# A change to a kernel

A Trainium2 kernel in raw Bass. Each change is traced through the code before it is run; then its result is given, and at the end why.

## The inputs

From the reference program:

~~~python
kernel_name = 'mk_audio_tower_d1_tok_audfeat512_r4_aff45f'
~~~

The reference program's inputs, by name, type and shape:

~~~text
x: float32 [32, 256, 64]
L0_tok_W: float32 [128, 320]
L0_tok_b: float32 [128]
L0_tok_gamma: float32 [128]
L0_tok_beta: float32 [128]
L0_attn_qkv_w: float32 [128, 384]
L0_attn_qkv_b: float32 [384]
L0_attn_rpb: float32 [16, 25]
L0_attn_proj_w: float32 [128, 128]
L0_attn_proj_b: float32 [128]
L0_ffn_Wg: float32 [128, 8]
L0_ffn_bg: float32 [8]
L0_ffn_W1: float32 [8, 128, 512]
L0_ffn_b1: float32 [8, 512]
L0_ffn_W2: float32 [8, 512, 128]
L0_ffn_b2: float32 [8, 128]
~~~

## The kernel

This version passes the check below. Parts that the changes do not touch are left out, as marked.

~~~python
import concourse.bass as bass
from concourse import mybir
from concourse.alu_op_type import AluOpType as ALU
from contextlib import ExitStack
F32 = mybir.dt.float32
F16 = mybir.dt.float16
I32 = mybir.dt.int32
ACT = mybir.ActivationFunctionType
AX = mybir.AxisListType
B, S, D = 32, 256, 64
TAPS = 5
L = S - TAPS + 1
C = 128
NTOK = B * L
HEADS, HD = 16, 8
KS = 13
HALF = KS // 2
NE, FF = 8, 512
FC = FF // C
EPS = 1e-5
QSCALE = float(HD) ** -0.5
CB = 2
CT = CB * L
NC = B // CB
TT = 126
TPC = CT // TT
NT = NC * TPC
SUB = 63
NG = CT // SUB
JA = 8
JB = KS - JA
SPB = L // SUB
LP = L + 2 * HALF
JS = SUB + 1
TOP = 2
BLK = 384
SPT = BLK // 128
NB = (TOP * NTOK + NE * (BLK - 1)) // BLK
REGION = NTOK + BLK
META = 4
ROW = C + META
MAXB = -(-NTOK // BLK)
WBUF = 2
XSCALE = 64.0
WSCALE = 64.0
HSCALE = 16.0
PSCALE = 16384.0
ROWS = {0: 0, SPB: 1, SPB - 1: 2, 2 * SPB - 1: 3}
for _g in range(NG):
    if _g not in ROWS:
        ROWS[_g] = len(ROWS)
GROUP = {r: g for g, r in ROWS.items()}
def view(t, parts, offset, *dims, part0=0):
    row = 1
    for n in t.shape[1:]:
        row *= n
    return bass.AP(tensor=t[:].tensor, offset=offset + part0 * row, ap=[[row, parts], *[list(d) for d in dims]])
def tower(nc, x, tok_W, tok_b, tok_gamma, tok_beta, qkv_w, qkv_b, rpb, proj_w, proj_b,
          Wg, bg, W1, b1, W2, b2, out):
    ctx = ExitStack()
    with ctx:
        def sb(name, shape, dt=F32):
            return ctx.enter_context(nc.sbuf_tensor(name, shape, dt))
        def sem(name):
            return ctx.enter_context(nc.semaphore(name))
# ... lines 66 to 69 left out
        head_expand = sb("head_expand", [128, NG, 128], F16)
        rel_bias = sb("rel_bias", [128, 2 * KS - 1])
        bias = sb("bias", [128, KS, SUB])
        w_nat = sb("w_nat", [C, TAPS * D])
        qkv_sb = sb("qkv_sb", [C, 3 * C])
# ... lines 75 to 84 left out
        before = sb("before", [TT, TT], F16)
# ... lines 86 to 88 left out
        result_row = sb("result_row", [TT, TOP, NT], I32)
        pad = sb("pad", [128, SPT, ROW])
        chan = sb("chan", [C, NTOK])
        tokens = sb("tokens", [TT + 1, NT, C])
        ids = [sb(f"ids{i}", [128, SPT], I32) for i in range(4)]
        ln_stats = sb("ln_stats", [TT, NT, 6])
        ln_a = sb("ln_a", [TT, NT])
        ln_b = sb("ln_b", [TT, NT])
        ln_c = sb("ln_c", [TT, NT])
        rstd = sb("rstd", [TT, NT])
        nmr = sb("nmr", [TT, NT])
        bn_st = sb("bn_st", [C, NC, 6])
        bn_mv = sb("bn_mv", [C, 2])
        bn_w = sb("bn_w", [C, 4])
        xn = [sb(f"xn{i}", [TT, TPC, C]) for i in range(2)]
        xnT = [sb(f"xnT{i}", [C, CT]) for i in range(2)]
        k = [sb(f"k{i}", [C, CB * LP]) for i in range(2)]
        v = [sb(f"v{i}", [C, CB * LP]) for i in range(2)]
        qk = [sb(f"qk{i}", [C, KS, CT]) for i in range(2)]
        xin = [view(qk[1], 128, i * 8 * D, [2 * D, 4], [1, 2 * D]) for i in range(4)]
        w_tap = view(qk[1], 128, 32 * D + 2 * CB * S, [C, 3], [1, C])
        w_tap_hi, w_tap_lo = (view(qk[1], 128, 32 * D + 2 * CB * S + 3 * C + h * 3 * C // 2, [1, 3 * C // 2]
                                   ).bitcast(F16).rearrange("p (a o) -> p a o", a=3) for h in range(2))
        xT_hi, xT_lo = ([view(qk[1], 128, 32 * D + (2 * h + i) * CB * S // 2, [1, CB * S // 2]).bitcast(F16)
                         for i in range(2)] for h in range(2))
        pv = chan
        w1_sb = view(qk[0], C, FC * CT, [FF, NE], [1, FF])
        w2_sb = view(qk[1], C, FC * CT, [FF, NE], [C, FC], [1, C])
        mx = sb("mx", [128, SUB])
        sm = sb("sm", [128, SUB])
        ln_sm = sb("ln_sm", [128, SUB])
        rs = sb("rs", [128, SUB])
        p_hi = sb("p_hi", [128, KS, SUB], F16)
        p_lo = sb("p_lo", [128, KS, SUB], F16)
        gxT = sb("gxT", [C, CT])
        zc = [gxT, sb("zc1", [C, CT]), view(k[1], C, 0, [1, CT]), view(v[1], C, 0, [1, CT])]
        gst = [sb(f"gst{i}", [TT, TPC, 6]) for i in range(2)]
        gmv = [sb(f"gmv{i}", [TT, TPC, 2]) for i in range(2)]
# ... lines 127 to 165 left out
        NW = NE * FF
        halves0 = view(qk[0], C, 0, [1, 3 * NW // 2]).bitcast(F16)
        halves1 = view(qk[1], C, 0, [1, NW // 2]).bitcast(F16)
        w1_hi, w1_lo, w2_hi, w2_lo = (h.rearrange("c (e f) -> c e f", e=NE) for h in (
            halves0[:, 0:NW], halves0[:, NW:2 * NW], halves0[:, 2 * NW:3 * NW], halves1))
# ... lines 171 to 173 left out
        FB = FC * BLK
# ... lines 175 to 177 left out
        ys = [view(pool_mem, 128, 4 * SPT * ROW + 2 * BLK + i * SPT * C, [C, SPT], [1, C]) for i in range(2)]
        comb = [view(qk[1], TT, NW // 2 + i * TOP * TPC * C, [TPC * C, TOP], [1, TPC * C]) for i in range(4)]
        slots = nc.dram_tensor("slots", (NE * REGION + BLK, ROW), F32, kind="Internal").ap()
        results = nc.dram_tensor("results", (TOP * NTOK, C), F32, kind="Internal").ap()
        w_halves = nc.dram_tensor("w_halves", (4, C, NE, FF), F16, kind="Internal").ap()
        banks = ctx.enter_context(nc.psum_tensor("banks", [128, 8 * 512], F32))
        bank = [banks[:, 512 * i:512 * i + 512] for i in range(8)]
        def by_key(first, parts=128):
            return view(banks, parts, 512 * first, [JS, KS], [1, SUB])
        s_par = sem("s_par")
        s_w = sem("s_w")
# ... lines 189 to 203 left out
        s_bn = sem("s_bn")
        s_bnsq = sem("s_bnsq")
        s_zc = sem("s_zc")
        s_zT = sem("s_zT")
        s_tok = sem("s_tok")
        s_lnst = sem("s_lnst")
        s_ln = sem("s_ln")
        s_lnsq = sem("s_lnsq")
        s_xn = sem("s_xn")
        s_xnTp = sem("s_xnTp")
        s_xnT = sem("s_xnT")
        s_qp = sem("s_qp")
        s_kp = sem("s_kp")
        s_vp = sem("s_vp")
        s_q = sem("s_q")
        s_k = sem("s_k")
        s_v = sem("s_v")
        s_qk = sem("s_qk")
        s_score = sem("s_score")
        s_sc = sem("s_sc")
        s_exp = sem("s_exp")
        s_ln_sm = sem("s_ln_sm")
        s_rs = sem("s_rs")
        s_hi = sem("s_hi")
        s_px = sem("s_px")
        s_pv = sem("s_pv")
        s_add = sem("s_add")
        s_proj = sem("s_proj")
        s_res = sem("s_res")
        s_g = sem("s_g")
        s_gexp = sem("s_gexp")
        s_gconst = sem("s_gconst")
        s_vecs = sem("s_vecs")
        s_cols = sem("s_cols")
        s_gstat = sem("s_gstat")
        s_gln = sem("s_gln")
        s_grstd = sem("s_grstd")
# ... lines 241 to 283 left out
        def wait(eng, semaphore, value):
            if isinstance(value, int) and value <= 0:
                return
            eng.wait_ge(semaphore, value)
        def valid(c):
            return not isinstance(c, int) or 0 <= c < NC
        def over_chunks(body):
            for c in range(-4, NC + 2):
                body(c, c % 2, lambda d: 0 <= c + d < NC)
        def over_blocks(engine, body):
            def fixed(b):
                body(b, b % 8, lambda d: 0 <= b + d < NB)
            rounds = (NB - 7) // 8
            last = 4 + 8 * rounds
            for b in range(-3, 4):
                fixed(b)
            with engine.Fori(0, rounds) as p:
                for u in range(8):
                    body(8 * p + 4 + u, (4 + u) % 8, lambda d: True)
            for b in range(last, NB + 3):
                fixed(b)
        def sent(b, par):
            return 8 * SPT * (b - par) + 16 * SPT
        def wait_alone(eng, semaphore, value):
            wait(eng, semaphore, value)
            if not isinstance(value, int):
                eng.sem_inc(s_passed, 1)
        def pad_regions(engine, experts):
            for e in experts:
                row = engine.value_load(tab_pad[0:1, e:e + 1], min_val=0, max_val=NE * REGION - BLK)
                engine.dma_start(slots[bass.ds(row, BLK), :].rearrange("(k p) c -> p k c", p=128), pad[:, :, :]
                                 ).then_inc(s_pads, 16)
        def earlier_sent(eng, g):
            if g >= 4:
                eng.wait_ge(s_scat[g % 4], ROUTES * (g // 4))
        def tile_rows(t, c):
            return t[0:TT, bass.ds(c * TPC, TPC), :]
        def chan_cols(c):
            return chan[:, bass.ds(c * CT, CT)]
        x_flat = x.rearrange("b s d -> (b s) d")
        out_flat = out.rearrange("b t c -> (b t) c")
        N_PAR = 5
        N_GCONST = 25
        TABLE = 15
        RANKS = 320
        GS = 16
        SLS = 6
        ROUTES = 16 * TOP * TPC
        ACT_HI = (1, 2)
        ADDS = 3 * CB
        SUMS = (0, 1, 8, 9, 12)
        SMS = 5
        LN_FIRST = 4 * TPC
        LN_STEPS = 7
        N_BIAS = NG
        @block.sync
        def _(sp):
            def load_x(c, buf, tiles=4):
                sp.dma_start(xin[buf][:, 0:tiles, :],
                             bass.AP(tensor=x.tensor, offset=c * CB * S * D, ap=[[D, 128], [128 * D, tiles], [1, 2 * D]])
                             ).then_inc(s_xin[buf], 16)
            sp.dma_start(w_nat[:, :], tok_W).then_inc(s_w, 16)
# ... lines 346 to 360 left out
            def load_weight(i):
                e, buf = i // 2, i % WBUF
                wait(sp, s_wlo, i - WBUF + 1)
                if i % 2:
                    sp.dma_start(wst[buf].rearrange("p (i c) -> p i c", i=FC),
                                 bass.AP(tensor=W2.tensor, offset=e * C * FF, ap=[[C, C], [C * C, FC], [1, C]])
                                 ).then_inc(s_wld[buf], 16)
                else:
                    sp.dma_start(wst[buf], bass.AP(tensor=W1.tensor, offset=e * C * FF, ap=[[FF, C], [1, FF]])
                                 ).then_inc(s_wld[buf], 16)
            def store_weight(i):
                e, buf = i // 2, i % WBUF
                sp.wait_ge(s_wlo, i + 1)
                for j, part in enumerate((wst_hi[buf], wst_lo[buf])):
                    sp.dma_start(bass.AP(tensor=w_halves.tensor, offset=(2 * (i % 2) + j) * C * NE * FF + e * FF,
                                         ap=[[NE * FF, C], [1, FF]]), part).then_inc(s_wst[buf], 16)
# ... lines 377 to 391 left out
            for i in range(NC // 4 - 1, NC):
                store_weight(i)
                if i + WBUF < NC:
                    load_weight(i + WBUF)
            sp.wait_ge(s_score, NC)
            for buf in range(WBUF):
                sp.wait_ge(s_wst[buf], 32 * NC // WBUF)
# ... lines 399 to 424 left out
            def fetch(c, u):
                for j in range(TOP):
                    sp.dma_start(comb[u][:, j, :].rearrange("p (t c) -> p t c", t=TPC),
                                 results[bass.ds(c * CT + j * NTOK, CT), :].rearrange("(t p) c -> p t c", p=TT)
                                 ).then_inc(s_comb[u], 16)
            def store(c):
                sp.wait_ge(s_acc, c + 1)
                sp.dma_start(out_flat[bass.ds(c * CT, CT), :].rearrange("(k p) c -> p k c", p=TT),
                             tile_rows(tokens, c)).then_inc(s_out, 16)
            for par in range(2):
# ... lines 435 to 445 left out
        def _(pool):
# ... lines 447 to 462 left out
            G = nc.gpsimd
# ... lines 464 to 497 left out
            def split_weight(i):
                buf = i % WBUF
                pool.wait_ge(s_wld[buf], 16 * (i // WBUF + 1))
                G.tensor_scalar(wst[buf], wst[buf], WSCALE, None, ALU.mult).then_inc(s_wscaled, 1)
                pool.wait_ge(s_wscaled, i + 1)
                wait(pool, s_wst[buf], 32 * (i // WBUF))
                G.tensor_copy(wst_hi[buf], wst[buf]).then_inc(s_whi, 1)
                pool.wait_ge(s_whi, i + 1)
                G.tensor_tensor(wst_lo[buf], wst[buf], wst_hi[buf], ALU.subtract).then_inc(s_wlo, 1)
# ... lines 507 to 512 left out
                    G.tensor_copy(xrow[j][buf][:, :, C:C + 1].bitcast(I32).rearrange("p t a -> p (t a)"),
                                  result_row[:, j, g * TPC:(g + 1) * TPC]).then_inc(s_meta, 1)
                pool.wait_ge(s_meta, TOP * g + TOP)
                pool.wait_ge(s_slot, SLS * g + SLS)
                pool.wait_ge(s_rows, g + 1)
                for j in range(TOP):
                    for t in range(TPC):
                        pool.indirect_dma_start(
                            out=slots, out_offset=bass.IndirectOffsetOnAxis(ap=idx[buf][:, j, t:t + 1], axis=0),
                            in_=xrow[j][buf][:, t, :], in_offset=None).then_inc(s_scat[buf], 16)
            def add_up(c):
                for b in range(CB):
                    pool.wait_ge(s_pv, NG * c + SPB * (b + 1))
                    for i, (to, other, n) in enumerate(((0, 4, 4), (8, 10, 2), (0, 2, 2))):
                        if i == 2:
                            pool.wait_ge(s_add, ADDS * c + 3 * b + 2)
                        into, more = (view(pv, C, CT * j + L * b, [CT, n], [1, L]) for j in (to, other))
                        G.tensor_tensor(into, into, more, ALU.add).then_inc(s_add, 1)
            def attention(c, par, inside):
                if inside(0):
                    add_up(c)
                if inside(-2):
                    send(c - 2)
            over_chunks(attention)
            def experts(b, u, inside):
                if inside(-2):
                    wait_alone(pool, s_ev, b - 1)
                    for k in range(SPT):
                        pool.indirect_dma_start(
                            out=results, out_offset=bass.IndirectOffsetOnAxis(ap=ids[(u - 2) % 4][:, k:k + 1], axis=0),
                            in_=ys[u % 2][:, k, :], in_offset=None,
                            bounds_check=TOP * NTOK - 1, oob_is_err=False).then_inc(s_ysc[u % 2], 16)
            over_blocks(nc.gpsimd, experts)
        @block.tensor
        def _(pe):
            pe.wait_ge(s_w, 16)
            pe.wait_ge(s_const, 4)
            nc.tensor.transpose(bank[7][:, 0:128], w_nat[:, 0:128], ident[:, :])
            nc.tensor.transpose(bank[7][:, 128:256], w_nat[:, 128:256], ident[:, :])
            nc.tensor.transpose(bank[7][0:64, 256:384], w_nat[:, 256:320], ident[:, :]).then_inc(s_wT, 1)
            def frames(c, buf, par):
                wait(pe, s_xTlo, c - 1)
                for t in range(4):
                    ins = nc.tensor.transpose(bank[par][:, 128 * t:128 * t + 128], xin[buf][:, t, :], ident[:, :])
                ins.then_inc(s_xTp, 1)
            def conv(c, par):
                pe.wait_ge(s_xT, c + 1)
                wait(pe, s_relu, c - 1)
                acc = bank[2 + par][:, 0:CT].rearrange("o (b t) -> o b t", b=CB)
                xh, xl = (x[par][:, :].rearrange("p (b s) -> p b s", b=CB) for x in (xT_hi, xT_lo))
                for m, (w, xv) in enumerate(((w_tap_hi, xh), (w_tap_lo, xh), (w_tap_hi, xl))):
                    if m == 2:
                        pe.wait_ge(s_xTlo, c + 1)
                    nc.tensor.matmul(acc, w[:, 0, :], xv[:, :, 0:L], start=(m == 0), stop=False)
                    nc.tensor.matmul(acc, w[:, 1, :], xv[:, :, 2:2 + L], start=False, stop=False)
                    ins = nc.tensor.matmul(acc, w[:, 2, :], xv[:, :, 4:4 + L], start=False, stop=(m == 2))
                ins.then_inc(s_conv, 1)
# ... lines 570 to 588 left out
            def tiles(c, u):
                pe.wait_ge(s_zc, c + 1)
                wait(pe, s_tok, c - 3)
                for t in range(TPC):
                    ins = nc.tensor.transpose(bank[4 + u][0:TT, C * t:C * t + C],
                                              zc[u][:, TT * t:TT * t + TT], ident[:, :])
                ins.then_inc(s_zT, 1)
            def transposes(n):
                pe.wait_ge(s_xn, n + 1)
                wait(pe, s_k, n)
                for t in range(TPC):
                    ins = nc.tensor.transpose(bank[0][:, TT * t:TT * t + TT], xn[n % 2][:, t, :], ident[0:TT, 0:TT])
                ins.then_inc(s_xnTp, 1)
            def queries(n):
                pe.wait_ge(s_xnT, n + 1)
                wait(pe, s_v, n)
                nc.tensor.matmul(bank[1][:, 0:CT], qkv_sb[:, 0:C], xnT[n % 2][:, :], start=True, stop=True
                                 ).then_inc(s_qp, 1)
            def keys(n):
                pe.wait_ge(s_xnT, n + 1)
                wait(pe, s_g, GS * (n - 4) + 1)
                nc.tensor.matmul(bank[0][:, 0:CT], qkv_sb[:, C:2 * C], xnT[n % 2][:, :], start=True, stop=True
                                 ).then_inc(s_kp, 1)
            def values(n):
                pe.wait_ge(s_qk, CB * n + CB)
                nc.tensor.matmul(bank[1][:, 0:CT], qkv_sb[:, 2 * C:3 * C], xnT[n % 2][:, :], start=True, stop=True
                                 ).then_inc(s_vp, 1)
            def scores(n):
                pe.wait_ge(s_qk, CB * n + CB)
                wait(pe, s_sc, SMS * n)
                wait(pe, s_slot, SLS * (n - 3) + 1)
                for j0, nj, b in ((0, JA, 2), (JA, JB, 3)):
                    nc.tensor.matmul(bank[b][:, 0:nj * JS].rearrange("p (j n) -> p j n", j=nj)[:, :, 0:SUB], ident[:, :],
                                     bias[:, j0:j0 + nj, :], start=True, stop=False)
                    for half in range(2):
                        for tile in range(NG // 2):
                            g = GROUP[2 * tile + half]
                            dst = bank[b][32 * tile:32 * tile + 32, 0:nj * JS]
                            ins = nc.tensor.matmul(dst.rearrange("p (j n) -> p j n", j=nj)[:, :, 0:SUB],
                                                   head_window[:, 16 - 16 * half:48 - 16 * half],
                                                   qk[n % 2][:, j0:j0 + nj, SUB * g:SUB * g + SUB],
                                                   start=False, stop=(half == 1))
                ins.then_inc(s_score, 1)
            def spread(c, between):
                pe.wait_ge(s_hi, c + 1)
                pe.wait_ge(s_sc, SMS * c + SMS)
                for g in range(NG):
                    wait(pe, s_pv, NG * c + g - 1)
# ... lines 637 to 646 left out
            def project(c):
                pe.wait_ge(s_pv, NG * c + NG)
                for b in range(CB):
                    pe.wait_ge(s_add, ADDS * c + 3 * b + 3)
                    for t in range(2 * b, 2 * b + 2):
                        dst = bank[6][0:TT, C * t:C * t + C]
                        for j in SUMS:
                            nc.tensor.matmul(dst, pv[:, CT * j + TT * t:CT * j + TT * t + TT], proj_sb[:, :],
                                             start=(j == SUMS[0]), stop=False)
                        ins = nc.tensor.matmul(dst, add_rows[:, :], tokens[:, c * TPC + t, :], start=False, stop=True)
                    ins.then_inc(s_proj, 1)
            def gate_transposes(g):
                pe.wait_ge(s_xrow, g + 1)
                pe.wait_ge(s_xnT, min(g + 5, NC))
                wait(pe, s_g, GS * (g - 1) + 1)
                for t in range(TPC):
                    ins = nc.tensor.transpose(bank[0][:, TT * t:TT * t + TT], xrow[0][g % 4][:, t, 0:C],
                                              ident[0:TT, 0:TT])
                ins.then_inc(s_gT, 1)
            def gate_logits(g):
                pe.wait_ge(s_gxT, g + 1)
                for t in range(TPC):
                    ins = nc.tensor.matmul(bank[0][0:TT, NE * t:NE * t + NE], gxT[:, TT * t:TT * t + TT], wg_sb[:, :],
                                           start=True, stop=True)
                ins.then_inc(s_lg, 1)
            def ranks(g):
                pe.wait_ge(s_g, GS * g + GS)
                wait(pe, s_slot, SLS * g)
                pe.wait_ge(s_sc, SMS * min(g + 3, NC))
                r = bank[3][0:TT, RANKS:RANKS + TPC * NE].rearrange("p (t e) -> p t e", t=TPC)
                nc.tensor.matmul(r, before[:, :], chosen[:, :, :], start=True, stop=False)
                for t in range(1, TPC):
                    nc.tensor.matmul(r[:, t:TPC, :], ones16[:, :], chosen[:, 0:TPC - t, :], start=False, stop=False)
                nc.tensor.matmul(r, ones16[:, :], view(counted, TT, 0, [0, TPC], [1, NE]), start=False, stop=True
                                 ).then_inc(s_rank, 1)
            def attention(c, par, inside):
                def between():
                    if inside(-2):
                        ranks(c - 2)
                if inside(2):
                    queries(c + 2)
                if inside(0):
                    spread(c, between)
                else:
                    between()
                if inside(-1):
                    gate_transposes(c - 1)
                if inside(1):
                    scores(c + 1)
                if inside(-1):
                    gate_logits(c - 1)
                if inside(0):
                    project(c)
                if inside(3) and c + 3 > 0:
                    keys(c + 3)
                if inside(2):
                    values(c + 2)
                if inside(4) and c + 4 > 1:
                    transposes(c + 4)
# ... lines 706 to 725 left out
            def block_transposes(b, buf):
                pe.wait_ge(s_xb[buf], 4 * (b - buf) + 16)
                wait(pe, s_xl, b)
                for t in range(SPT):
                    ins = nc.tensor.transpose(bank[4][:, 128 * t:128 * t + 128], xb[buf][:, t, 0:C], ident[:, :])
                ins.then_inc(s_xbT, 1)
            def inner(b, par, e):
                pe.wait_ge(s_xl, b + 1)
                for i in range(FC):
                    wait(pe, s_gelu, FC * (b - 1) + i + 1)
                    of_expert = (slice(None), bass.ds(e, 1), slice(C * i, C * i + C))
                    hi, lo = (w[of_expert].rearrange("p a c -> p (a c)") for w in (w1_hi, w1_lo))
                    dst = bank[i][:, 0:BLK]
                    nc.tensor.matmul(dst, hi, xh[par][:, :], start=True, stop=False)
                    nc.tensor.matmul(dst, hi, xl[par][:, :], start=False, stop=False)
                    nc.tensor.matmul(dst, lo, xh[par][:, :], start=False, stop=True
                                     ).then_inc(s_h, 1)
# ... lines 743 to 758 left out
            def expert_of(b):
                return nc.tensor.value_load(tab_e[0:1, bass.ds(b, 1)], min_val=0, max_val=NE - 1)
            held = {}
            def experts(b, u, inside):
                if inside(1):
                    block_transposes(b + 1, (u + 1) % 4)
                if inside(0):
                    held["inner"] = expert_of(b)
                    inner(b, u % 2, held["inner"])
                if inside(-1):
                    outer(b - 1, (u - 1) % 2, held["outer"] if u != 4 else expert_of(b - 1))
                held["outer"] = held.get("inner")
            over_blocks(nc.tensor, experts)
        @block.scalar
        def _(act):
# ... lines 774 to 778 left out
            def keep_frames(c, par):
                act.wait_ge(s_xTp, c + 1)
                wait(act, s_conv, c - 1)
                nc.scalar.activation(xT_hi[par][:, :], bank[par][:, :], ACT.Copy, scale=XSCALE).then_inc(s_xT, 1)
            def relu(c, par):
                act.wait_ge(s_conv, c + 1)
                nc.scalar.activation(chan_cols(c), bank[2 + par][:, 0:CT], ACT.Relu, bias=tok_b_c,
                                     scale=1.0 / (XSCALE * WSCALE)).then_inc(s_relu, 1)
            keep_frames(0, 0)
            for c in range(1, 4):
                keep_frames(c, c % 2)
                if c == 1:
                    act.wait_ge(s_cols, 1)
                    nc.scalar.copy(cols[:, 0:7 + NE * FC], bank[6][:, 0:7 + NE * FC]).then_inc(s_cols, 1)
                    act.wait_ge(s_cols, 2)
                relu(c - 1, (c - 1) % 2)
# ... lines 795 to 804 left out
            def affine(c, u):
                wait(act, s_zT, c - 3)
                nc.scalar.activation(zc[u][:, :], chan_cols(c), ACT.Identity, bias=bn_w[:, 0:1], scale=bn_w[:, 3:4]
                                     ).then_inc(s_zc, 1)
            def keep_tiles(c, u):
                act.wait_ge(s_zT, c + 1)
                nc.scalar.copy(tile_rows(tokens, c), bank[4 + u][0:TT, :].rearrange("p (t c) -> p t c", t=TPC)
                               ).then_inc(s_tok, 1)
            affine(0, 0)
# ... lines 814 to 817 left out
            def affine_and_keep(c, u):
                affine(c, u)
                keep_tiles(c - 2, (u - 2) % 4)
            def deviations(n, tiles):
                act.wait_ge(s_ln, LN_STEPS + (LN_STEPS + 2) * n)
                nc.scalar.activation(ln_c[:, tiles], ln_b[:, tiles], ACT.Sqrt).then_inc(s_lnsq, 1)
            def normalise(n):
                wait(act, s_xnTp, n - 1)
                if n == 4:
                    act.wait_ge(s_ln, 2 * (LN_STEPS + 2))
                for t in range(TPC):
                    i = n * TPC + t
                    ins = nc.scalar.activation(xn[n % 2][:, t, :], tokens[0:TT, i, :], ACT.Identity,
                                               bias=nmr[:, i:i + 1], scale=rstd[:, i:i + 1])
                ins.then_inc(s_xn, 1)
            def upper_probabilities(c):
                act.wait_ge(s_sc, SMS * c + 4)
                wait(act, s_px, NG * c)
                nc.scalar.copy(p_hi[:, :, :], by_key(2)).then_inc(s_hi, 1)
            def exponentials(n):
                act.wait_ge(s_sc, SMS * n + 2)
                nc.scalar.activation(by_key(2), by_key(2), ACT.Exp).then_inc(s_exp, 1)
            def reciprocal_sums(n):
                act.wait_ge(s_sc, SMS * n + 3)
                nc.scalar.activation(ln_sm[:, :], sm[:, :], ACT.Ln).then_inc(s_ln_sm, 1)
                act.wait_ge(s_ln_sm, n + 1)
                nc.scalar.activation(rs[:, :], ln_sm[:, :], ACT.Exp, scale=-1.0).then_inc(s_rs, 1)
            def new_tokens(c):
                act.wait_ge(s_proj, CB * c + CB)
                nc.scalar.activation(tile_rows(tokens, c), bank[6][0:TT, :].rearrange("p (t c) -> p t c", t=TPC),
                                     ACT.Copy, scale=1.0 / PSCALE).then_inc(s_res, 1)
            def deviations_again(g):
                act.wait_ge(s_gstat, g + 1)
                nc.scalar.activation(gln[:, :], gmv[g % 2][:, :, 1], ACT.Ln, bias=eps_c[:, 0:1]).then_inc(s_gln, 1)
                act.wait_ge(s_gln, g + 1)
                nc.scalar.activation(grstd[g % 2][:, :], gln[:, :], ACT.Exp, scale=-0.5).then_inc(s_grstd, 1)
            def token_rows(g):
                act.wait_ge(s_gnmr, g + 1)
                earlier_sent(act, g)
                for j in range(TOP):
                    for t in range(TPC):
                        ins = nc.scalar.activation(xrow[j][g % 4][:, t, 0:C], tokens[0:TT, g * TPC + t, :], ACT.Identity,
                                                   bias=gnmr[g % 2][:, t:t + 1], scale=grstd[g % 2][:, t:t + 1])
                    ins.then_inc(s_rows if j else s_xrow, 1)
            def rows_transposed(g):
                act.wait_ge(s_gT, g + 1)
                wait(act, s_lg, g)
                nc.scalar.copy(gxT[:, :], bank[0][:, 0:CT]).then_inc(s_gxT, 1)
            def keep_transposed(n):
                act.wait_ge(s_xnTp, n + 1)
                wait(act, s_vp, n - 1)
                nc.scalar.copy(xnT[n % 2][:, :], bank[0][:, 0:CT]).then_inc(s_xnT, 1)
            def keep_queries(n):
                act.wait_ge(s_qp, n + 1)
                nc.scalar.activation(bank[1][:, 0:CT], bank[1][:, 0:CT], ACT.Identity, bias=qb_c, scale=QSCALE
                                     ).then_inc(s_q, 1)
            def padded(dst, b, shift):
                nc.scalar.activation(view(dst, C, HALF, [LP, CB], [1, L]),
                                     bank[b][:, 0:CT].rearrange("p (b n) -> p b n", b=CB), ACT.Identity, bias=shift)
                return nc.scalar.activation(
                    view(dst, C, 0, [LP, CB], [L + HALF, 2], [1, HALF]),
                    view(banks, C, 512 * b + HALF + 1, [L, CB], [L - 2 * KS + HALF, 2], [1, HALF]), ACT.Identity, bias=shift)
            def keep_keys(n):
                act.wait_ge(s_kp, n + 1)
                wait(act, s_qk, CB * (n - 1))
                padded(k[n % 2], 0, qkv_b_c[:, 1:2]).then_inc(s_k, 1)
            def keep_values(n):
                act.wait_ge(s_vp, n + 1)
                wait(act, s_pv, NG * (n - 1))
                padded(v[n % 2], 1, qkv_b_c[:, 2:3]).then_inc(s_v, 1)
            def gate_exponentials(g):
                act.wait_ge(s_g, GS * g + 3)
                nc.scalar.activation(pr[:, :, :], lg[:, :, :], ACT.Exp).then_inc(s_gexp, 1)
            def attention(c, par, inside):
                if inside(2):
                    keep_queries(c + 2)
                if inside(-1):
                    token_rows(c - 1)
                if inside(4) and c + 4 > 1:
                    normalise(c + 4)
                if inside(-1):
                    rows_transposed(c - 1)
                if inside(1):
                    exponentials(c + 1)
                if inside(-1):
                    gate_exponentials(c - 1)
                if inside(1):
                    reciprocal_sums(c + 1)
                if inside(0):
                    new_tokens(c)
                if inside(1):
                    upper_probabilities(c + 1)
                if inside(3) and c + 3 > 0:
                    keep_keys(c + 3)
                if inside(0):
                    deviations_again(c)
                if inside(2):
                    keep_values(c + 2)
                if inside(4) and c + 4 > 1:
                    keep_transposed(c + 4)
# ... lines 918 to 975 left out
        def _(dve):
            V = nc.vector
# ... lines 978 to 983 left out
            def lower_frames(c, par):
                wait(dve, s_conv, c - 1)
                dve.wait_ge(s_xT, c + 1)
                V.scalar_tensor_tensor(xT_lo[par][:, :], bank[par][:, :], XSCALE, xT_hi[par][:, :], ALU.mult,
                                       ALU.subtract).then_inc(s_xTlo, 1)
            for c in range(3):
                lower_frames(c, c % 2)
            def stats(c):
                dve.wait_ge(s_relu, c + 1)
                V.bn_stats(bn_st[:, bass.ds(c, 1), :].rearrange("p a s -> p (a s)"), chan_cols(c)).then_inc(s_bnst, 1)
# ... lines 994 to 997 left out
            dve.wait_ge(s_cols, 2)
            V.tensor_copy(bias[:, :, :], view(rel_bias, 128, HALF, [1, KS], [0, SUB])).then_inc(s_bn, 1)
            V.tensor_scalar(qb_c, cols[:, 4:5], QSCALE, None, ALU.mult)
            dve.wait_ge(s_bn, 1)
            for n in range(HALF):
                V.tensor_copy(bias[0:32, 0:HALF - n, n], rel_bias[0:32, KS + HALF:KS + 2 * HALF - n])
                V.tensor_copy(bias[32:64, KS - HALF + n:KS, SUB - 1 - n], rel_bias[32:64, n:HALF])
            with V.Fori(1, NC // 4) as p:
                for u in range(4):
# ... lines 1007 to 1016 left out
            dve.wait_ge(s_bn, 3)
            V.tensor_tensor(bn_w[:, 3:4], bn_w[:, 2:3], gamma_c, ALU.mult).then_inc(s_bn, 1)
            dve.wait_ge(s_bn, 4)
            V.tensor_tensor(bn_mv[:, 1:2], bn_mv[:, 0:1], bn_w[:, 3:4], ALU.mult).then_inc(s_bn, 1)
            dve.wait_ge(s_bn, 5)
            V.tensor_tensor(bn_w[:, 0:1], beta_c, bn_mv[:, 1:2], ALU.subtract).then_inc(s_bn, 1)
            dve.wait_ge(s_bn, 6)
            def tile_stats(c):
                wait_alone(dve, s_tok, c + 1)
                for t in range(TPC):
                    i = c * TPC + t
                    ins = V.bn_stats(ln_stats[:, bass.ds(i, 1), :].rearrange("p a s -> p (a s)"),
                                     tokens[0:TT, bass.ds(i, 1), :].rearrange("p a c -> p (a c)"))
                ins.then_inc(s_lnst, 1)
            def norm_step(n, i, ins):
                ins.then_inc(s_ln, 1)
                dve.wait_ge(s_ln, (LN_STEPS + 2) * n + i)
            def variances(n, tiles):
                me, ve, mo, vo = (ln_stats[:, tiles, i] for i in (1, 2, 4, 5))
                a, b, c = (t[:, tiles] for t in (ln_a, ln_b, ln_c))
                norm_step(n, 1, V.tensor_tensor(a, me, mo, ALU.subtract))
                norm_step(n, 2, V.tensor_tensor(b, ve, vo, ALU.add))
                norm_step(n, 3, V.tensor_tensor(c, me, mo, ALU.add))
                norm_step(n, 4, V.tensor_tensor(a, a, a, ALU.mult))
                norm_step(n, 5, V.tensor_scalar(b, b, 1.0 / C, EPS, ALU.mult, ALU.add))
                norm_step(n, 6, V.scalar_tensor_tensor(b, a, 0.25, b, ALU.mult, ALU.add))
                norm_step(n, 7, V.tensor_scalar(a, c, -0.5, None, ALU.mult))
            def factors(n, tiles):
                dve.wait_ge(s_lnsq, n + 1)
                norm_step(n, 8, V.reciprocal(rstd[:, tiles], ln_c[:, tiles]))
                norm_step(n, 9, V.tensor_tensor(nmr[:, tiles], ln_a[:, tiles], rstd[:, tiles], ALU.mult))
            first, rest = slice(0, LN_FIRST), slice(LN_FIRST, NT)
            for c in range(4):
                tile_stats(c)
            dve.wait_ge(s_lnst, 4)
            variances(0, first)
            for c in range(4, 8):
                tile_stats(c)
            factors(0, first)
            with V.Fori(2, NC // 4) as p:
                for u in range(4):
                    tile_stats(4 * p + u)
            dve.wait_ge(s_lnst, NC)
            variances(1, rest)
            def products(c, par, b):
                if b == 0:
                    dve.wait_ge(s_q, c + 1)
                    dve.wait_ge(s_k, c + 1)
                    wait(dve, s_score, c - 1)
                V.tensor_tensor(view(qk[par], C, L * b, [CT, KS], [1, L]),
                                view(banks, C, 512 + L * b, [0, KS], [1, L]),
                                view(k[par], C, LP * b, [1, KS], [1, L]), ALU.mult).then_inc(s_qk, 1)
            by_token = view(banks, 128, 2 * 512, [1, SUB], [JS, KS])
            def softmax_step(c, i):
                dve.wait_ge(s_sc, SMS * c + i - 1)
            def softmax_less_max(c):
                dve.wait_ge(s_score, c + 1)
                V.tensor_reduce(mx[:, :], by_token, AX.X, ALU.max).then_inc(s_sc, 1)
                softmax_step(c, 2)
                V.tensor_tensor(by_key(2), by_key(2), view(mx, 128, 0, [0, KS], [1, SUB]), ALU.subtract
                                ).then_inc(s_sc, 1)
            def softmax_sum(c):
                dve.wait_ge(s_exp, c + 1)
                V.tensor_reduce(sm[:, :], by_token, AX.X, ALU.add).then_inc(s_sc, 1)
            def softmax_scale(c):
                dve.wait_ge(s_rs, c + 1)
                V.scalar_tensor_tensor(by_key(2), by_key(2), PSCALE, view(rs, 128, 0, [0, KS], [1, SUB]),
                                       ALU.mult, ALU.mult).then_inc(s_sc, 1)
            def softmax_lower(c):
                dve.wait_ge(s_hi, c + 1)
                V.tensor_tensor(p_lo[:, :, :], by_key(2), p_hi[:, :, :], ALU.subtract).then_inc(s_sc, 1)
            def weigh(c, par, between=lambda g: None):
                for g in range(NG):
                    if g % SPB == 0:
                        wait(dve, s_proj, CB * (c - 1) + g // SPB + 1)
                    dve.wait_ge(s_px, NG * c + g + 1)
                    b, t = divmod(g, SPB)
                    V.tensor_tensor(view(pv, C, SUB * g, [CT, KS], [1, SUB]), by_key(4 + 2 * (g % 2)),
                                    view(v[par], C, LP * b + SUB * t, [1, KS], [1, SUB]), ALU.mult).then_inc(s_pv, 1)
                    between(g)
            def residual_stats(c):
                dve.wait_ge(s_res, c + 1)
                for t in range(TPC):
                    V.bn_stats(gst[c % 2][:, t, :], tokens[0:TT, c * TPC + t, :]).then_inc(s_gtile, 1)
            def residual_moments(c):
                dve.wait_ge(s_gtile, TPC * (c + 1))
                wait(dve, s_grstd, c - 1)
                for t in range(TPC):
                    ins = V.bn_aggr(gmv[c % 2][:, t, :], gst[c % 2][:, t, :])
                ins.then_inc(s_gstat, 1)
            def residual_shift(c):
                dve.wait_ge(s_grstd, c + 1)
                wait(dve, s_rows, c - 1)
                V.scalar_tensor_tensor(gnmr[c % 2][:, :], gmv[c % 2][:, :, 0], -1.0, grstd[c % 2][:, :], ALU.mult, ALU.mult
                                       ).then_inc(s_gnmr, 1)
            def per_tile(t):
                return view(t, TT, 0, [1, TPC], [0, NE])
            def gate_read(g):
                dve.wait_ge(s_lg, g + 1)
                V.tensor_tensor(lg[:, :, :], bank[0][0:TT, 0:TPC * NE].rearrange("p (t e) -> p t e", t=TPC),
                                view(bg_sb, TT, 0, [0, TPC], [1, NE]), ALU.add).then_inc(s_g, 1)
                dve.wait_ge(s_g, GS * g + 1)
                V.tensor_reduce(gm[:, :], lg[:, :, :], AX.X, ALU.max).then_inc(s_g, 1)
                dve.wait_ge(s_g, GS * g + 2)
                V.tensor_tensor(lg[:, :, :], lg[:, :, :], per_tile(gm), ALU.subtract).then_inc(s_g, 1)
            def gate_sum(g):
                dve.wait_ge(s_gexp, g + 1)
                V.tensor_reduce(gs[:, :], pr[:, :, :], AX.X, ALU.add).then_inc(s_g, 1)
            def gate_reciprocal(g):
                dve.wait_ge(s_g, GS * g + 4)
                V.reciprocal(gm[:, :], gs[:, :]).then_inc(s_g, 1)
            def gate_probabilities(g):
                dve.wait_ge(s_g, GS * g + 5)
                V.tensor_tensor(pr[:, :, :], pr[:, :, :], per_tile(gm), ALU.mult).then_inc(s_g, 1)
                dve.wait_ge(s_g, GS * g + 6)
            def gate_pick(g, j, i):
# ... lines 1133 to 1147 left out
                elif i == 3:
                    ins = V.tensor_tensor(h, h, rank, ALU.mult)
                elif i == 4:
                    ins = V.tensor_reduce(gs[:, :], h, AX.X, ALU.max)
                elif i == 5:
                    ins = V.tensor_tensor(h, rank, per_tile(gs), ALU.is_equal)
                elif j == 0:
                    ins = V.scalar_tensor_tensor(lg[:, :, :], h, -2.0, pr[:, :, :], ALU.mult, ALU.add)
                else:
                    ins = V.tensor_tensor(chosen[:, :, :], hot[:, 0, :, :], hot[:, 1, :, :], ALU.add)
                ins.then_inc(s_pr if (j, i) == (0, 6) else s_hot if (j, i) == (1, 5) else s_g, 1)
            def gate_pick_all(g, j):
                for i in range(1, 7):
                    gate_pick(g, j, i)
            def slot_ranks(g):
                dve.wait_ge(s_rank, g + 1)
                V.tensor_tensor(slot[:, :, :], bank[3][0:TT, RANKS:RANKS + TPC * NE].rearrange("p (t e) -> p t e", t=TPC),
                                view(region, TT, 0, [0, TPC], [1, NE]), ALU.add).then_inc(s_slot, 1)
            def slot_hits(g):
                dve.wait_ge(s_slot, SLS * g + 1)
                V.tensor_tensor(hit[:, :, :, :].rearrange("p j t e -> p j (t e)"),
                                hot[:, :, :, :].rearrange("p j t e -> p j (t e)"),
                                view(slot, TT, 0, [0, TOP], [1, TPC * NE]), ALU.mult).then_inc(s_slot, 1)
            def slot_step(g, i):
                if i == 0:
# ... lines 1173 to 1190 left out
            def attention(c, par, inside):
                def slots_between(g):
                    if inside(-2) and 2 <= g:
                        slot_step(c - 2, g - 2)
                if inside(0):
                    weigh(c, par, slots_between)
                elif inside(-2):
                    for i in range(6):
                        slot_step(c - 2, i)
                if inside(2):
                    products(c + 2, par, 0)
                if inside(1):
                    softmax_less_max(c + 1)
                if inside(2):
                    products(c + 2, par, 1)
                if inside(-1):
                    gate_read(c - 1)
                if inside(1):
                    softmax_sum(c + 1)
                if inside(-1):
                    gate_sum(c - 1)
                    gate_reciprocal(c - 1)
                    gate_probabilities(c - 1)
                if inside(1):
                    softmax_scale(c + 1)
                if inside(0):
                    residual_stats(c)
                    residual_moments(c)
                if inside(-1):
                    gate_pick_all(c - 1, 0)
                if inside(1):
                    softmax_lower(c + 1)
                if inside(-1):
                    gate_pick_all(c - 1, 1)
                if inside(0):
                    residual_shift(c)
# ... lines 1227 to 1230 left out
            def step(ins):
                n[0] += 1
                ins.then_inc(s_table, 1)
                dve.wait_ge(s_table, n[0])
# ... lines 1235 to 1237 left out
            step(V.tensor_reduce(tb_blocks[:, :], tb_k[:, :, :], AX.X, ALU.add))
            step(V.tensor_tensor(tb_tmp[:, :, :], view(tb_blocks, 1, 0, [0, NE], [1, NE]), tb_tri[:, :, :], ALU.mult))
            step(V.tensor_reduce(tb_ends[:, :], tb_tmp[:, :, :], AX.X, ALU.add))
            step(V.tensor_tensor(tb_past[:, :, :], view(tb_id, 1, 0, [1, NB], [0, NE]),
                                 view(tb_ends, 1, 0, [0, NB], [1, NE]), ALU.is_ge))
            step(V.tensor_reduce(tb_e[:, :], tb_past[:, :, :], AX.X, ALU.add))
            step(V.tensor_tensor(tb_past[:, :, :], tb_past[:, :, :], view(tb_blocks, 1, 0, [0, NB], [1, NE]), ALU.mult))
            step(V.tensor_reduce(tb_s[:, :], tb_past[:, :, :], AX.X, ALU.add))
            step(V.tensor_tensor(tb_s[:, :], tb_id[:, :], tb_s[:, :], ALU.subtract))
            step(V.tensor_scalar(tb_u[:, :], tb_e[:, :], float(NE), float(BLK), ALU.is_lt, ALU.mult))
            step(V.tensor_tensor(tb_s[:, :], tb_s[:, :], tb_u[:, :], ALU.mult))
            step(V.tensor_scalar(tab_e[:, :], tb_e[:, :], float(NE - 1), None, ALU.min))
            step(V.scalar_tensor_tensor(tab_row[:, :], tb_e[:, :], float(REGION), tb_s[:, :], ALU.mult, ALU.add))
            step(V.tensor_tensor(tab_pad[:, :], tb_n[0:1, :], region[0:1, :], ALU.add))
            assert n[0] == TABLE
            def evacuate(b, par, e):
                dve.wait_ge(s_y, b + 1)
                wait(dve, s_ysc[par], sent(b - 2, par))
                V.scalar_tensor_tensor(
                    ys[par][:, :, :], bank[5 + par][:, 0:BLK].rearrange("p (k c) -> p k c", k=SPT),
                    1.0 / (HSCALE * WSCALE), view(b2_sb, 128, e * C, [0, SPT], [1, C]), ALU.mult, ALU.add
                    ).then_inc(s_ev, 1)
            def result_rows(b, buf):
                wait(dve, s_ysc[buf % 2], sent(b - 4, buf % 2))
                V.tensor_copy(ids[buf][:, :], xb[buf][:, :, C:C + 1].bitcast(I32).rearrange("p k a -> p (k a)")
                              ).then_inc(s_ids, 1)
            def lower_input(b, par):
                dve.wait_ge(s_xh, b + 1)
                V.scalar_tensor_tensor(xl[par][:, :], bank[4][:, 0:BLK], XSCALE, xh[par][:, :], ALU.mult,
                                       ALU.subtract).then_inc(s_xl, 1)
            def upper(b, par, i):
                dve.wait_ge(s_gelu, FC * b + i + 1)
                V.tensor_scalar(act_hi[par][:, BLK * i:BLK * i + BLK], act32[par][:, BLK * i:BLK * i + BLK], HSCALE,
                                None, ALU.mult).then_inc(s_hi32, 1)
            def lower(b, par, i):
                if i in ACT_HI:
                    dve.wait_ge(s_act_hi, len(ACT_HI) * b + ACT_HI.index(i) + 1)
                else:
                    dve.wait_ge(s_hi32, 2 * b + (1 if i == 0 else 2))
                V.scalar_tensor_tensor(act_lo[par][:, BLK * i:BLK * i + BLK], act32[par][:, BLK * i:BLK * i + BLK],
                                       HSCALE, act_hi[par][:, BLK * i:BLK * i + BLK], ALU.mult, ALU.subtract
                                       ).then_inc(s_split, 1)
# ... lines 1280 to 1296 left out
            def combine(c, u):
                dve.wait_ge(s_first, c + 1)
                V.tensor_tensor(tile_rows(tokens, c), tile_rows(tokens, c),
                                comb[u][:, 0, :].rearrange("p (t c) -> p t c", t=TPC), ALU.add).then_inc(s_sum, 1)
                dve.wait_ge(s_sum, c + 1)
                for t in range(TPC):
                    i = c * TPC + t
                    row = tokens[0:TT, bass.ds(i, 1), :].rearrange("p a c -> p (a c)")
                    ins = V.scalar_tensor_tensor(row, comb[u][:, 1, C * t:C * t + C], weight[:, 1, bass.ds(i, 1)],
                                                 row, ALU.mult, ALU.add)
                ins.then_inc(s_acc, 1)
# ... lines 1308 to 1311 left out
_INS = ["x", "L0_tok_W", "L0_tok_b", "L0_tok_gamma", "L0_tok_beta", "L0_attn_qkv_w", "L0_attn_qkv_b",
        "L0_attn_rpb", "L0_attn_proj_w", "L0_attn_proj_b", "L0_ffn_Wg", "L0_ffn_bg", "L0_ffn_W1", "L0_ffn_b1",
        "L0_ffn_W2", "L0_ffn_b2"]
def kernel(**inputs):
# ... lines 1316 to 1321 left out
    for name in _INS:
        a = _np.ascontiguousarray(inputs[name])
        arrays[f"in_{name}_dram"] = a
        args.append(nc.dram_tensor(f"in_{name}_dram", a.shape, _mybir.dt.from_np(a.dtype), kind="ExternalInput").ap())
    out = nc.dram_tensor("out_dram", (B, L, C), F32, kind="ExternalOutput").ap()
# ... lines 1327 to 1330 left out
~~~

## The check

Each version is built for the chip and then run in the instruction-level simulator with its race detector on. The run must end, and the outputs must be finite and agree with the reference within bounds. A version can fail by a data race, a semaphore race, a deadlock, NaN or inf, wrong values, a read of memory that it has not written, or a refusal by the build. The simulator fills memory that was never written with NaN and refuses most reads of bytes that still belong to an earlier tile. The race detector takes semaphore waits and drains, with what follows from them, as order. Queue order serves between TensorE's matmuls and transposes, except in the row-tile case below; on another engine it does not order a compute instruction's write after an earlier compute instruction's read, whatever the distance. It also counts as data races, when nothing orders them, two engines on one PSUM bank and 32-partition quadrant, reads included; two matmuls from different row tiles of one tiling mode into one bank and quadrant; and two Pool instructions in which different Q7 cores both read or both write the same 16 partitions, the cores being counted from each operand's start partition. A wait on an engine's compute instruction covers its earlier compute instructions. Most reads of SBUF or PSUM bytes last written under another tensor's name are refused, padding included.

## Change 1, to the kernel above

~~~diff
--- before.py
+++ after.py
@@ -29,6 +29,7 @@
 NG = CT // SUB
 JA = 8
 JB = KS - JA
+JP = 3
 SPB = L // SUB
 LP = L + 2 * HALF
 JS = SUB + 1
@@ -219,6 +220,7 @@
         s_k = sem("s_k")
         s_v = sem("s_v")
         s_qk = sem("s_qk")
+        s_qk_last = sem("s_qk_last")
         s_score = sem("s_score")
         s_sc = sem("s_sc")
         s_exp = sem("s_exp")
@@ -528,7 +530,18 @@
                             pool.wait_ge(s_add, ADDS * c + 3 * b + 2)
                         into, more = (view(pv, C, CT * j + L * b, [CT, n], [1, L]) for j in (to, other))
                         G.tensor_tensor(into, into, more, ALU.add).then_inc(s_add, 1)
+            def last_products(c, par):
+                pool.wait_ge(s_q, c + 1)
+                pool.wait_ge(s_k, c + 1)
+                wait(pool, s_score, c - 1)
+                for b in range(CB):
+                    ins = G.tensor_tensor(view(qk[par], C, CT * (KS - JP) + L * b, [CT, JP], [1, L]),
+                                          view(banks, C, 512 + L * b, [0, JP], [1, L]),
+                                          view(k[par], C, LP * b + KS - JP, [1, JP], [1, L]), ALU.mult)
+                ins.then_inc(s_qk_last, 1)
             def attention(c, par, inside):
+                if inside(2):
+                    last_products(c + 2, par)
                 if inside(0):
                     add_up(c)
                 if inside(-2):
@@ -611,10 +624,12 @@
                                  ).then_inc(s_kp, 1)
             def values(n):
                 pe.wait_ge(s_qk, CB * n + CB)
+                pe.wait_ge(s_qk_last, n + 1)
                 nc.tensor.matmul(bank[1][:, 0:CT], qkv_sb[:, 2 * C:3 * C], xnT[n % 2][:, :], start=True, stop=True
                                  ).then_inc(s_vp, 1)
             def scores(n):
                 pe.wait_ge(s_qk, CB * n + CB)
+                pe.wait_ge(s_qk_last, n + 1)
                 wait(pe, s_sc, SMS * n)
                 wait(pe, s_slot, SLS * (n - 3) + 1)
                 for j0, nj, b in ((0, JA, 2), (JA, JB, 3)):
@@ -880,6 +895,7 @@
             def keep_keys(n):
                 act.wait_ge(s_kp, n + 1)
                 wait(act, s_qk, CB * (n - 1))
+                wait(act, s_qk_last, n - 1)
                 padded(k[n % 2], 0, qkv_b_c[:, 1:2]).then_inc(s_k, 1)
             def keep_values(n):
                 act.wait_ge(s_vp, n + 1)
@@ -1063,9 +1079,9 @@
                     dve.wait_ge(s_q, c + 1)
                     dve.wait_ge(s_k, c + 1)
                     wait(dve, s_score, c - 1)
-                V.tensor_tensor(view(qk[par], C, L * b, [CT, KS], [1, L]),
-                                view(banks, C, 512 + L * b, [0, KS], [1, L]),
-                                view(k[par], C, LP * b, [1, KS], [1, L]), ALU.mult).then_inc(s_qk, 1)
+                V.tensor_tensor(view(qk[par], C, L * b, [CT, KS - JP], [1, L]),
+                                view(banks, C, 512 + L * b, [0, KS - JP], [1, L]),
+                                view(k[par], C, LP * b, [1, KS - JP], [1, L]), ALU.mult).then_inc(s_qk, 1)
             by_token = view(banks, 128, 2 * 512, [1, SUB], [JS, KS])
             def softmax_step(c, i):
                 dve.wait_ge(s_sc, SMS * c + i - 1)
~~~

### Trace

1. The hunks in order.
- `JP = 3` is a new constant: three of the KS = 13 key offsets.
- `s_qk_last` is a new semaphore.
- `last_products(c, par)` is new on `pool`: it waits on `s_q`, `s_k` and `s_score`, then issues two `G.tensor_tensor` multiplies into `qk[par]` at key rows 10 to 12. They read `banks` at offset 512 (bank 1) and `k[par]`. The second increments `s_qk_last`.
- The Pool `attention` calls it for c + 2 before `add_up(c)`.
- `values` and `scores` on the tensor queue gain `s_qk_last >= n + 1`.
- `keep_keys` on the scalar queue gains `s_qk_last >= n - 1`.
- `products` on the vector queue shrinks from 13 to 10 key rows.

2. Index coverage first. `products` writes rows j = 0..9 at `CT*j + L*b`, with CT = 2 * 252 = 504. `last_products` starts at `CT * (KS - JP) + L * b`, that is 5040 + 252b, and covers j = 10, 11, 12. The last element is 5040 + 2*504 + 252 + 251 = 6551, and `qk[i]` holds 13 * 504 = 6552 per partition. The k view starts at `LP*b + 10` with LP = 252 + 12 = 264; its last element is 264 + 10 + 2 + 251 = 527, and k holds 2 * 264 = 528. Rows 0..9 and 10..12 partition the thirteen, so the arithmetic is complete and in bounds.

3. Each operand's memory. `qk` and `k` come from `sb(...)`, so they are SBUF and Pool may address them. The middle operand is `view(banks, C, 512 + L * b, [0, JP], [1, L])`. `banks` is declared `ctx.enter_context(nc.psum_tensor("banks", [128, 8 * 512], F32))`, and `view` builds the access pattern on `t[:].tensor`, the same PSUM tensor. Element 512 is bank 1, where `queries` writes and `keep_queries` rewrites in place: `nc.scalar.activation(bank[1][:, 0:CT], bank[1][:, 0:CT], ACT.Identity, bias=qb_c, scale=QSCALE)`. The scaled queries exist only there; no printed line copies them to SBUF.

4. Can Pool read it? `G = nc.gpsimd`, so the instruction is a GpSimd one with a PSUM input. The Trainium skill's page "PSUM — Partial Sum Buffer" states that GpSimd has no read port and no write port to PSUM, and that an instruction of that engine with a PSUM operand fails the verifier in the compiler back end. The rule concerns any operand, so an input counts as an output would.

5. Does any existing Pool line show such a read being allowed? The printed Pool work: `split_weight` uses `wst`, `wst_hi`, `wst_lo`; the metadata copy uses `xrow` and `result_row`; `add_up` uses `pv`, which is `chan`, an SBUF tensor; the indirect DMAs use SBUF and DRAM. None of the printed ones touches `banks`. The preamble of the Pool block and parts of `send` are left out and decide nothing about this new operand, whose memory is fixed by printed lines.

6. Is the instruction emitted at all? `over_chunks` runs c from -4 to NC + 1 in Python, with NC = 16. `inside(2)` holds for 0 <= c + 2 < 16, so for c = -2 to 13; `last_products` is traced for chunks 0 to 15, two multiplies each, 32 instructions. No runtime condition guards them, so the first is met on building chunk 0, before anything is simulated.

7. The remaining places: the counting of the new semaphore. One increment per chunk; the value after chunk n is n + 1, which is what `values` and `scores` require. At n = 0 both wait for 1, at n = 7 for 8, at n = 15 for 16, and 16 increments exist. A single increment on the second instruction covers the first, since a wait on an engine's compute instruction covers its earlier compute instructions.

8. Would the waits cycle? For chunk 0, Pool at c = -2 needs `s_q >= 1` and `s_k >= 1`, and `s_score` needs -1, which `wait` drops. `keep_queries(0)` follows from `queries(0)`, whose wait `s_v >= 0` is dropped. The middle trip c = 5 issues `last_products(7)`, with `s_q >= 8`, `s_k >= 8`, `s_score >= 6`. `scores(5)` was issued at c = 4, needing `s_qk_last >= 6`, given at c = 3. On the Pool queue `add_up(5)` comes after `last_products(7)`; `project(5)` waits on the sums and precedes `keys(8)` and `values(7)`, neither of which gives `s_q` or `s_k` for chunk 7. `keys(7)` was issued at c = 4. The printed lines show no cycle.

9. Overwrites. `keep_keys(n)` rewrites `k[n % 2]`, last read for chunk n - 2; `wait(act, s_qk_last, n - 1)` means chunks up to n - 2 are multiplied, which closes that reuse. `values(n)` overwrites bank 1 after `s_qk_last >= n + 1`, closing the query reuse. `qk[par]` for chunk c is rewritten after `s_score >= c - 1`, so `scores(c - 2)` has read it.

10. If the build let the read through, what would come next? `products(c, par, 0)` on the vector queue and `last_products` on Pool wait on the same three semaphores, and nothing orders one against the other. Both read bank 1 over all four quadrants, so two engines could be on one bank and quadrant together, which the check counts as a data race. That stands behind the operand fault, because it needs a built kernel.

11. Weighing. Index coverage, semaphore counts and buffer reuse close. Two faults remain: a GpSimd instruction with a PSUM input, certain on all 32 new instructions and met at the build, and an unordered pair of readers on bank 1, met only in a run. The first ranks ahead. The forecast is that the build refuses the kernel because of the `view(banks, ...)` operand in `last_products`.

Verdict before the run: the build refuses it (chance of passing: 2 in 100).

### Result

The version was refused by the build.

~~~text
ValueError: I-963 (InstTensorTensor): ins[0], tensor 'banks', is in PSUM, which the Pool engine (nc.gpsimd) cannot read or write, and the compiler refuses it. Issue this instruction on nc.vector or nc.scalar, or give it a tensor in SBUF
  line 549, in _: over_chunks(attention)
  line 294, in over_chunks: body(c, c % 2, lambda d: 0 <= c + d < NC)
  line 544, in attention: last_products(c + 2, par)
  line 538, in last_products: ins = G.tensor_tensor(view(qk[par], C, CT * (KS - JP) + L * b, [CT, JP], [1, L]),
~~~

## Trying a fix

Steps 3 and 4 found it: `ins[0]`, tensor 'banks', is the query view in `last_products`. An SBUF copy is needed. Writing queries to `zc[1]`, unused in printed attention, and reading them there in `products` too also removes step 10's two readers of bank 1.

~~~diff
--- before.py
+++ after.py
@@ -537,5 +537,5 @@
                 for b in range(CB):
                     ins = G.tensor_tensor(view(qk[par], C, CT * (KS - JP) + L * b, [CT, JP], [1, L]),
-                                          view(banks, C, 512 + L * b, [0, JP], [1, L]),
+                                          view(zc[1], C, L * b, [0, JP], [1, L]),
                                           view(k[par], C, LP * b + KS - JP, [1, JP], [1, L]), ALU.mult)
                 ins.then_inc(s_qk_last, 1)
@@ -885,5 +885,5 @@
             def keep_queries(n):
                 act.wait_ge(s_qp, n + 1)
-                nc.scalar.activation(bank[1][:, 0:CT], bank[1][:, 0:CT], ACT.Identity, bias=qb_c, scale=QSCALE
+                nc.scalar.activation(zc[1][:, :], bank[1][:, 0:CT], ACT.Identity, bias=qb_c, scale=QSCALE
                                      ).then_inc(s_q, 1)
             def padded(dst, b, shift):
@@ -1081,5 +1081,5 @@
                     wait(dve, s_score, c - 1)
                 V.tensor_tensor(view(qk[par], C, L * b, [CT, KS - JP], [1, L]),
-                                view(banks, C, 512 + L * b, [0, KS - JP], [1, L]),
+                                view(zc[1], C, L * b, [0, KS - JP], [1, L]),
                                 view(k[par], C, LP * b, [1, KS - JP], [1, L]), ALU.mult).then_inc(s_qk, 1)
             by_token = view(banks, 128, 2 * 512, [1, SUB], [JS, KS])
~~~

All Pool operands are now in SBUF. `s_qp` covers the earlier `tiles` reads of `zc[1]`, likely queued before it. Chunk n + 1 overwrites the queries only after both product semaphores, `values(n)`, `s_v` and `queries(n + 1)`. No space, semaphore or wait is added, and bank 1 loses its product readers. The main risk is a left-out line that uses `zc[1]` during attention; that seems modest. Chance of passing: 85 in 100.

The patched version passed the check.

The run confirms that the build takes the patched version and that the checker finds no race on `zc[1]`; it was not run on a chip. The patch cures the fault: `last_products` has only SBUF inputs, and it keeps its three key rows on Pool. No part of the change is given up, and no wait is added. That `tiles` is queued before `queries(0)`, and that no left-out line uses `zc[1]` during attention, was guessed at left-out lines. The change of `products` was not tested alone.

## Why change 1 failed

The rule that decides the case is in the message and on the Trainium skill's PSUM page: GpSimd can neither read nor write PSUM. The call is made in plain Python as the kernel is built, so no wait and no loop count matters.

Before the change, all thirteen key rows were multiplied in `products` by `V.tensor_tensor`. The vector engine may read PSUM, and that instruction had one PSUM input, the queries in bank 1.

On a chip. The build refuses this version, so no program exists and nothing reaches a chip.

The trace in hindsight. Step 4 decided it, on step 3's facts. The arithmetic of steps 2 and 6 holds: last `qk` element 5040 + 1008 + 252 + 251 = 6551 of 6552; 16 chunks, 32 multiplies.

Step 5 sets aside left-out Pool lines, and step 8 does not show where chunk 0's keys are issued; the verdict needs neither.

Step 10's race between the two bank 1 readers was not run. The patched version does not have it, because both read `zc[1]`. Its pass supports steps 7 to 9 on counts, cycles and reuse only for that version, in which step 9's chain through `values(n)` guards `zc[1]` as well as bank 1.

To carry over. When work is moved from the vector queue to Pool, check the memory of every operand, inputs included: one left in PSUM must first be written to SBUF by an engine that can read PSUM, and both the reuse of that SBUF memory and any other readers left on the bank need their order checked.
